# First full version of the one-layer language-model tower: token gather with override rows, complex-scan attention and ternary feed-forward, hand-synchronised over five engines in 16 blocks of 512 tokens

A Trainium2 kernel in raw Bass, reviewed for correctness before it was run.

## The reference

~~~python
import numpy as np
import jax
import jax.numpy as jnp
def _softmax(x, axis=-1):
    return jax.nn.softmax(x, axis=axis)
def _gelu(x):
    return jax.nn.gelu(x, approximate=True)
def _silu(x):
    return jax.nn.silu(x)
def _sigmoid(x):
    return jax.nn.sigmoid(x)
def _layernorm(x, axis=-1, eps=1e-05):
    m = jnp.mean(x, axis=axis, keepdims=True)
    v = jnp.var(x, axis=axis, keepdims=True)
    return (x - m) / jnp.sqrt(v + eps)
def _scatter_add(tgt, idx, src, axis=0):
    return tgt.at[idx].add(src)
def _segment_sum(src, seg, n):
    return jax.ops.segment_sum(src, seg, n)
kernel_name = 'mk_lm_tower_d1_tok_ids2048_r4_72dcc9'
def setup_inputs(seed: int=0):
    np.random.seed(seed)
    _w = jnp.asarray
    def _rec_inputs():
        import jax
        import jax.numpy as jnp
        _rk = jax.random.key(seed)
        x = jax.random.randint(jax.random.fold_in(_rk, 1), (32, 256), 0, 32000, jnp.int32)
        return x
    x = _rec_inputs()
    def _L0_tok_setup():
        import jax, jax.numpy as jnp
        import numpy as np
        VOCAB = 32000
        DIM = 512
        B, S = (8, 1024)
        TOKEN_IDS = np.arange(31996, 32000)
        key = jax.random.key(seed)
        k1, k2, k3 = jax.random.split(key, 3)
        weight = jax.random.normal(k1, (VOCAB, DIM), dtype=jnp.float32) * 0.02
        extra = jax.random.normal(k2, (len(TOKEN_IDS), DIM), dtype=jnp.float32) * 0.02
        input_ids = jax.random.randint(k3, (B, S), 0, VOCAB, dtype=jnp.int32)
        input_ids = input_ids.at[:, :len(TOKEN_IDS)].set(jnp.asarray(TOKEN_IDS, dtype=jnp.int32)[None, :])
        return {'input_ids': input_ids, 'weight': weight, 'extra': extra}
    _L0_tok_all = _L0_tok_setup()
    _L0_tok_in = {k: v for k, v in _L0_tok_all.items() if k in ('weight', 'extra')}
    del _L0_tok_all
    def _L0_attn_setup():
        import jax, jax.numpy as jnp
        import numpy as np
        B, T, C = (4, 1024, 512)
        key = jax.random.key(seed)
        k0, k1, k2, k3 = jax.random.split(key, 4)
        s = 0.02
        x = jax.random.normal(k0, (B, T, C), jnp.float32)
        W_act = jax.random.normal(k1, (C, 2 * C), jnp.float32) * s
        W_val = jax.random.normal(k2, (C, C), jnp.float32) * s
        W_rec = jax.random.normal(k3, (C, 2 * C), jnp.float32) * s
        return {'x': x, 'W_act': W_act, 'W_val': W_val, 'W_rec': W_rec}
    _L0_attn_all = _L0_attn_setup()
    _L0_attn_in = {k: v for k, v in _L0_attn_all.items() if k in ('W_act', 'W_val', 'W_rec')}
    del _L0_attn_all
    def _L0_ffn_setup():
        import jax, jax.numpy as jnp
        import numpy as np
        def ternary_quantize(t, threshold, scale):
            return jnp.where(t > threshold, scale, jnp.where(t < -threshold, -scale, 0.0)).astype(t.dtype)
        key = jax.random.key(seed)
        k1, k2, k3 = jax.random.split(key, 3)
        B, S, D = (4, 1024, 512)
        x = jax.random.normal(k1, (B, S, D), dtype=jnp.float32)
        weight = jax.random.normal(k2, (D, D), dtype=jnp.float32) * 0.02
        rram_variation = jax.random.normal(k3, (D, D), dtype=jnp.float32) * 0.05
        return {'x': x, 'weight': weight, 'rram_variation': rram_variation}
    _L0_ffn_all = _L0_ffn_setup()
    _L0_ffn_in = {k: v for k, v in _L0_ffn_all.items() if k in ('weight', 'rram_variation')}
    del _L0_ffn_all
    return {'x': x, 'L0_tok_weight': _L0_tok_in['weight'], 'L0_tok_extra': _L0_tok_in['extra'], 'L0_attn_W_act': _L0_attn_in['W_act'], 'L0_attn_W_val': _L0_attn_in['W_val'], 'L0_attn_W_rec': _L0_attn_in['W_rec'], 'L0_ffn_weight': _L0_ffn_in['weight'], 'L0_ffn_rram_variation': _L0_ffn_in['rram_variation']}
def reference(x, L0_tok_weight, L0_tok_extra, L0_attn_W_act, L0_attn_W_val, L0_attn_W_rec, L0_ffn_weight, L0_ffn_rram_variation):
    import jax
    import jax.numpy as jnp
    def _L0_tok_ref(input_ids, weight, extra):
        import jax, jax.numpy as jnp
        import numpy as np
        VOCAB = 32000
        DIM = 512
        B, S = (8, 1024)
        TOKEN_IDS = np.arange(31996, 32000)
        n_over = extra.shape[0]
        over_idx = jnp.full((VOCAB,), -1, dtype=jnp.int32).at[jnp.asarray(TOKEN_IDS, dtype=jnp.int32)].set(jnp.arange(n_over, dtype=jnp.int32))
        oi = over_idx[input_ids]
        base = weight[input_ids]
        repl = extra[jnp.clip(oi, 0, n_over - 1)]
        return jnp.where((oi >= 0)[..., None], repl, base)
    def _L0_attn_ref(x, W_act, W_val, W_rec):
        import jax, jax.numpy as jnp
        import numpy as np
        B, T, C = (4, 1024, 512)
        Bx, Tx, Cx = x.shape
        shifted = jnp.concatenate([jnp.zeros_like(x[:, :1]), x[:, :-1]], axis=1)
        ct = jnp.concatenate([shifted, x], axis=-1)
        xv = jax.nn.sigmoid(jax.nn.relu(jnp.einsum('btk,ck->btc', ct, W_act)))
        z = xv.reshape(Bx, Tx, Cx // 2, 2)
        re, im = (z[..., 0], z[..., 1])
        mag = jnp.sqrt(re * re + im * im)
        m = jax.lax.cummax(mag, axis=1)
        re, im = (re / m, im / m)
        def cmul(a, b):
            ar, ai = a
            br, bi = b
            return (ar * br - ai * bi, ar * bi + ai * br)
        re_p, im_p = jax.lax.associative_scan(cmul, (re, im), axis=1)
        kv = jnp.stack([re_p, im_p], axis=-1).reshape(Bx, Tx, Cx)
        r = jax.nn.sigmoid(jax.nn.relu(jnp.einsum('btk,ck->btc', ct, W_rec)))
        return jnp.einsum('btk,ck->btc', kv, W_val) * r ** 4
    def _L0_ffn_ref(x, weight, rram_variation):
        import jax, jax.numpy as jnp
        import numpy as np
        def ternary_quantize(t, threshold, scale):
            return jnp.where(t > threshold, scale, jnp.where(t < -threshold, -scale, 0.0)).astype(t.dtype)
        TH_X, SC_X = (0.33, 0.5)
        TH_W, SC_W = (0.2, 0.6)
        x_q = ternary_quantize(x, TH_X, SC_X)
        w_q = ternary_quantize(weight, TH_W, SC_W)
        w_rram = w_q + rram_variation
        return jnp.einsum('bsd,od->bso', x_q, w_rram)
    h = _L0_tok_ref(x, L0_tok_weight, L0_tok_extra)
    h = h + _L0_attn_ref(_layernorm(h, axis=-1), L0_attn_W_act, L0_attn_W_val, L0_attn_W_rec)
    h = h + _L0_ffn_ref(_layernorm(h, axis=-1), L0_ffn_weight, L0_ffn_rram_variation)
    return h
_drawn_inputs = setup_inputs
def setup_inputs(seed=0):
    import zlib
    import numpy as np
    out = dict(_drawn_inputs(seed))
    spreads = {}
    factors = {'L0_tok_extra': 93.112}
    for name, (base, spread) in spreads.items():
        noise = np.random.default_rng([zlib.crc32(name.encode()), seed]).standard_normal(out[name].shape)
        drawn = base * np.exp(spread * noise) if base else spread * noise
        out[name] = jnp.asarray(drawn.astype(out[name].dtype))
    for name, factor in factors.items():
        out[name] = (out[name] * factor).astype(out[name].dtype)
    return out
~~~

## The kernel

A first version; none has passed the check yet.

The kernel gathers embedding rows from a table with the four override rows appended, then runs two layernorm stages. Weights and activations are split into fp16 high and low parts, so that three fp16 products stand in for an fp32 one. The complex prefix product becomes a running sum of log-moduli and a running sum of angles, rebuilt with Exp and Sin. The second half of block i-1 is interleaved with the first half of block i, on alternating buffers and explicit semaphores, with the first two and last three trips peeled around a loop.

~~~python
from contextlib import ExitStack
import numpy as np
import concourse.bass as bass
from concourse import mybir
ALU = mybir.AluOpType
ACT = mybir.ActivationFunctionType
AX = mybir.AxisListType
F32 = mybir.dt.float32
F16 = mybir.dt.float16
I32 = mybir.dt.int32
P = 128
BATCH, SEQ, DIM, VOCAB, EXTRA = 32, 256, 512, 32000, 4
TOKENS = BATCH * SEQ
BLOCK = 512
NBLK = TOKENS // BLOCK
NSEQ = BLOCK // SEQ
TT = BLOCK // P
KT = DIM // P
PAIRS = KT // 2
SEQ_COLS = SEQ + 2
EPS = 1e-5
X_SCALE = 256.0
KV_SCALE = 2.0 ** 14
W_EXP = 13
EXP_MASK = 0x7F800000
MAGIC = 1.5 * 2.0 ** 23
TWO_PI = float(np.float32(2 * np.pi))
HALF_PI = float(np.float32(np.pi / 2))
PI_IN = 3.1415925
X_THRESHOLD, W_THRESHOLD, W_LEVEL = 0.33, 0.2, 0.6
SD, SA = 14, 9
def is_block(i, n):
    return isinstance(i, int) and i == n
def phase_steps():
    steps, total = np.zeros(SEQ, np.float32), 0.0
    for t in range(SEQ):
        want = ((t + 1) % 8) * np.pi / 4
        if want > np.pi:
            want -= 2 * np.pi
        steps[t] = np.float32(want - total)
        total += float(steps[t])
    return steps
def tower_kernel(nc, x, table, w_act, w_val, w_rec, w_ffn, w_var, steps, out):
    with ExitStack() as ctx:
        def sb(name, shape, dt=F32):
            return ctx.enter_context(nc.sbuf_tensor(name, shape, dt))
        def sem(name):
            return ctx.enter_context(nc.semaphore(name))
        bank = [ctx.enter_context(nc.psum_tensor(f"bank{b}", [P, 512], F32)) for b in range(8)]
        ident = sb("ident", [P, P])
        ident16 = sb("ident16", [P, P], F16)
        step_row = sb("step_row", [P, SEQ])
        half = sb("half", [P, TT])
        half_pi = sb("half_pi", [P, 1])
        wact_t = [sb(f"wact_{n}", [P, 2 * KT, DIM], F16) for n in ("hi", "lo")]
        wrec_t = [sb(f"wrec_{n}", [P, 2 * KT, DIM], F16) for n in ("hi", "lo")]
        wval_t = [sb(f"wval_{n}", [P, KT, DIM], F16) for n in ("hi", "lo")]
        wffn_t = [sb(f"wffn_{n}", [P, KT, DIM], F16) for n in ("hi", "lo")]
        ids_i = sb("ids_i", [TOKENS // P, P], I32)
        ids_f = sb("ids_f", [TOKENS // P, P])
        over = sb("over", [P, TOKENS // P])
        rows = sb("rows", [P, TOKENS // P], I32)
        rows_now = sb("rows_now", [P, 2, TT], I32)
        h = sb("h", [P, 2, TT, DIM])
        h1 = sb("h1", [P, 2, TT, DIM])
        xn = sb("xn", [P, TT, DIM])
        xT = [[sb(f"xT_{n}{b}", [P, KT, NSEQ, SEQ_COLS], F16) for n in ("hi", "lo")] for b in range(2)]
        z = sb("z", [P, PAIRS, 2, BLOCK])
        ab = sb("ab", [P, PAIRS, 2, BLOCK])
        cd = sb("cd", [P, PAIRS, 2, BLOCK])
        kv = [sb(f"kv_{n}", [P, PAIRS, 2, BLOCK], F16) for n in ("hi", "lo")]
        r4 = sb("r4", [P, TT, DIM])
        y = sb("y", [P, TT, DIM])
        below = sb("below", [P, TT, DIM], F16)
        q = sb("q", [P, TT, DIM], F16)
        qT = sb("qT", [P, KT, BLOCK], F16)
        stats = [sb(f"stats{n}", [P, TT, 6]) for n in (1, 2)]
        mv = [sb(f"mv{n}", [P, TT, 2]) for n in (1, 2)]
        ve = [sb(f"ve{n}", [P, TT]) for n in (1, 2)]
        rstd = [sb(f"rstd{n}", [P, TT]) for n in (1, 2)]
        nbias = [sb(f"nbias{n}", [P, TT]) for n in (1, 2)]
        w_stage = sb("w_stage", [P, 4096])
        wact_n = w_stage[:, :].rearrange("p (c k) -> p c k", c=KT)
        wrec_n = h1[:, :, :, :].rearrange("p a t n -> p (a t n)").rearrange("p (c k) -> p c k", c=KT)
        wval_n = w_stage[:, 0:2048].rearrange("p (c k) -> p c k", c=KT)
        wffn_n = w_stage[:, 2048:4096]
        wvar_n = y[:, :, :].rearrange("p c k -> p (c k)")
        level = sb("level", [P, 2048])
        NW = 4
        amax = sb("amax", [P, NW])
        amax_all = sb("amax_all", [P, NW])
        amax_pos = sb("amax_pos", [P, NW])
        pow2 = sb("pow2", [P, NW])
        wscale = sb("wscale", [P, NW])
        unscale = sb("unscale", [P, NW])
        UNSCALE = [2.0 ** -W_EXP / X_SCALE, 2.0 ** -W_EXP / X_SCALE,
                   2.0 ** -W_EXP / KV_SCALE, 2.0 ** -W_EXP * 0.5]
        s_wdma = [sem(f"s_wdma{n}") for n in ("act", "rec", "val", "ffn", "var")]
        s_ids, s_steps = sem("s_ids_loaded"), sem("s_steps_loaded")
        s_const = sem("s_constants")
        s_idsf, s_idsT, s_over, s_rows = sem("s_ids_float"), sem("s_ids_T"), sem("s_over"), sem("s_rows")
        s_idf, s_id16 = sem("s_ident"), sem("s_ident16")
        s_pad = sem("s_xT_zero_cols")
        s_amax, s_amaxall = sem("s_amax"), sem("s_amax_all")
        s_sc = sem("s_scale_steps")
        s_lvl = sem("s_ffn_levels")
        s_wps, s_whi, s_wlo = sem("s_w_transposed"), sem("s_w_hi"), sem("s_w_lo")
        s_now, s_gath = sem("s_rows_now"), sem("s_gathered")
        s_bn = [sem(f"s_bn{n}") for n in (1, 2)]
        s_held = [sem(f"s_wait_carrier_{e}") for e in ("pool", "dve")]
        s_mv = [sem(f"s_mv{n}") for n in (1, 2)]
        s_ve = [sem(f"s_ve{n}") for n in (1, 2)]
        s_rstd = [sem(f"s_rstd{n}") for n in (1, 2)]
        s_nb = [sem(f"s_nbias{n}") for n in (1, 2)]
        s_xn = sem("s_xn")
        s_xps, s_xhi, s_xlo = sem("s_x_transposed"), sem("s_xT_hi"), sem("s_xT_lo")
        s_aps, s_z = sem("s_act_product"), sem("s_z")
        s_sd = [sem(f"s_scan_dve{p}") for p in range(PAIRS)]
        s_sa = [sem(f"s_scan_act{p}") for p in range(PAIRS)]
        s_kvhi, s_kvlo = sem("s_kv_hi"), sem("s_kv_lo")
        s_vps, s_t, s_h1 = sem("s_val_product"), sem("s_val_gated"), sem("s_h1")
        s_y, s_below, s_q = sem("s_y"), sem("s_below"), sem("s_q")
        s_qps, s_qT = sem("s_q_transposed"), sem("s_qT")
        s_rps, s_rsig, s_rmax = sem("s_rec_product"), sem("s_r_sigmoid"), sem("s_r_max")
        s_r2, s_r4 = sem("s_r2"), sem("s_r4")
        s_fps, s_fin, s_out = sem("s_ffn_product"), sem("s_final"), sem("s_stored")
        out_v = out.rearrange("b s d -> (b s) d")
        ACT_W, REC_W, VAL_W, FFN_W = range(NW)
        W_FIRST = {ACT_W: 0, REC_W: 2 * KT, VAL_W: 4 * KT, FFN_W: 5 * KT}
        W_BANKS = {ACT_W: 2 * KT, REC_W: 2 * KT, VAL_W: KT, FFN_W: KT}
        W_DST = {ACT_W: wact_t, REC_W: wrec_t, VAL_W: wval_t, FFN_W: wffn_t}
        W_ALL = 6 * KT
        def w_bank(n):
            return bank[n] if n < 2 * KT else bank[n % 4]
        block = ctx.enter_context(nc.Block())
        def iterations(engine, body):
            body(0, 0, False, True)
            body(1, 1, True, True)
            with engine.Fori(2, NBLK - 2, 2) as i:
                body(i, 0, True, True)
                body(i + 1, 1, True, True)
            body(NBLK - 2, 0, True, True)
            body(NBLK - 1, 1, True, True)
            body(NBLK, 0, True, False)
        @block.sync
        def _(sp):
            sp.dma_start(ids_i[:, :], x.rearrange("b (a p) -> (b a) p", p=P)).then_inc(s_ids, 16)
            sp.dma_start(wact_n.rearrange("p (r two) k -> p r two k", two=2),
                         w_act.rearrange("(r p two) k -> p r two k", p=P, two=2)).then_inc(s_wdma[0], 16)
            sp.dma_start(step_row[:, :], steps[:, :]).then_inc(s_steps, 16)
            sp.dma_start(wrec_n, w_rec.rearrange("(c p) k -> p c k", p=P)).then_inc(s_wdma[1], 16)
            sp.dma_start(wvar_n.rearrange("p (c k) -> p c k", c=KT),
                         w_var.rearrange("(c p) k -> p c k", p=P)).then_inc(s_wdma[4], 16)
            sp.wait_ge(s_wps, 2 * KT)
            sp.wait_ge(s_amax, 1)
            sp.dma_start(wval_n, w_val.rearrange("(c p) k -> p c k", p=P)).then_inc(s_wdma[2], 16)
            sp.dma_start(wffn_n.rearrange("p (c k) -> p c k", c=KT),
                         w_ffn.rearrange("(c p) k -> p c k", p=P)).then_inc(s_wdma[3], 16)
            def store(i, par, second, first):
                if not second:
                    return
                sp.wait_ge(s_fin, 4 * i)
                sp.dma_start(out_v[bass.ds((i - 1) * BLOCK, BLOCK), :].rearrange("(t p) d -> p t d", p=P),
                             h1[:, 1 - par, :, :]).then_inc(s_out, 16)
            iterations(sp, store)
            sp.wait_ge(s_out, 16 * NBLK)
        @block.gpsimd
        def _(pool):
            pool.memset(ident[:, :], 0.0).then_inc(s_idf, 1)
            pool.memset(half[:, :], -0.5).then_inc(s_const, 1)
            pool.wait_ge(s_idf, 1)
            pool.affine_select(out=ident[:, :], in_=ident[:, :], compare_op=ALU.not_equal, fill=1.0,
                               base=0, pattern=[[-1, P]], channel_multiplier=1).then_inc(s_idf, 1)
            pool.wait_ge(s_idf, 2)
            pool.tensor_copy(ident16[:, :], ident[:, :]).then_inc(s_id16, 1)
            def gather(i, par):
                if is_block(i, 0):
                    pool.wait_ge(s_rows, 1)
                pool.tensor_copy(rows_now[:, par, :], rows[:, bass.ds(i * TT, TT)]).then_inc(s_now, 1)
                pool.wait_ge(s_now, i + 1)
                pool.sem_inc(s_held[0], 1)
                for t in range(TT):
                    pool.indirect_dma_start(
                        h[:, par, t, :], None, table,
                        bass.IndirectOffsetOnAxis(ap=rows_now[:, par, t:t + 1], axis=0),
                    ).then_inc(s_gath, 16)
            def inverse_sqrt(n, i):
                pool.wait_ge(s_ve[n], i + 1)
                pool.tensor_tensor(rstd[n][:, :], ve[n][:, :], half[:, :], ALU.pow).then_inc(s_rstd[n], 1)
            def weight_max(w):
                pool.wait_ge(s_amax, w + 1)
                pool.partition_all_reduce(amax_all[:, w:w + 1], amax[:, w:w + 1], P,
                                          bass.bass_isa.ReduceOp.max).then_inc(s_amaxall, 1)
            def body(i, par, second, first):
                if is_block(i, 0):
                    pool.wait_ge(s_const, 1)
                    gather(0, 0)
                    weight_max(ACT_W)
                    inverse_sqrt(0, 0)
                    gather(1, 1)
                    for w in (REC_W, VAL_W, FFN_W):
                        weight_max(w)
                    inverse_sqrt(0, 1)
                    return
                more = not (is_block(i, NBLK - 1) or is_block(i, NBLK))
                if more:
                    pool.wait_ge(s_h1, 4 * i)
                    gather(i + 1, 1 - par)
                inverse_sqrt(1, i - 1)
                if more:
                    inverse_sqrt(0, i + 1)
            iterations(pool, body)
        @block.tensor
        def _(pe):
            def weight_transposes(w, natural):
                for k in range(W_BANKS[w]):
                    n = W_FIRST[w] + k
                    if n >= 2 * KT + 4:
                        pe.wait_ge(s_wlo, n - 3)
                    for c in range(KT):
                        ins = pe.transpose(w_bank(n)[:, c * P:(c + 1) * P], natural(c, k), ident[:, :])
                    ins.then_inc(s_wps, 1)
            def x_slice(par, part, kk, t0, n):
                src = xT[par][part][:, kk % KT, :, :]
                off = 1 if kk < KT else 2
                if t0 is None:
                    return src[:, :, off:off + SEQ]
                return src[:, t0 // SEQ, off + t0 % SEQ:off + t0 % SEQ + n]
            PARTS = ((0, 0), (0, 1), (1, 0))
            def body(i, par, second, first):
                if is_block(i, 0):
                    pe.wait_ge(s_idf, 2)
                    pe.wait_ge(s_idsf, 1)
                    pe.transpose(bank[7][:, 0:TOKENS // P], ids_f[:, :], ident[0:TOKENS // P, 0:TOKENS // P])\
                        .then_inc(s_idsT, 1)
                    pe.wait_ge(s_wdma[0], 16)
                    pe.wait_ge(s_rows, 1)
                    weight_transposes(ACT_W, lambda c, k: wact_n[:, c, k * P:(k + 1) * P])
                    pe.wait_ge(s_wlo, 4)
                if is_block(i, 1):
                    pe.wait_ge(s_wlo, W_ALL)
                if first:
                    for k in range(KT):
                        for t in range(TT):
                            if k == 0:
                                pe.wait_ge(s_xn, 4 * i + t + 1)
                            ins = pe.transpose(bank[k][:, t * P:(t + 1) * P],
                                               xn[:, t, k * P:(k + 1) * P], ident[:, :])
                        ins.then_inc(s_xps, 1)
                    if is_block(i, 0):
                        pe.wait_ge(s_wlo, 2 * KT)
                    pe.wait_ge(s_xhi, 4 * i + 4)
                    pe.wait_ge(s_xlo, 4 * i + 4)
                    for c in range(KT):
                        if is_block(i, 1):
                            pe.wait_ge(s_rsig, c + 1)
                        elif not is_block(i, 0):
                            pe.wait_ge(s_fin, 4 * i - 7 + c)
                        n = 0
                        for k in range(2 * KT):
                            for a, b in PARTS:
                                ins = pe.matmul(bank[4 + c][:, :].rearrange("p (s t) -> p s t", s=NSEQ),
                                                wact_t[a][:, k, c * P:(c + 1) * P],
                                                x_slice(par, b, k, None, 0),
                                                start=(n == 0), stop=(n == 6 * KT - 1))
                                n += 1
                        ins.then_inc(s_aps, 1)
                if second:
                    pe.wait_ge(s_kvhi, 2 * i)
                    pe.wait_ge(s_kvlo, 2 * i)
                    for t in range(TT):
                        n = 0
                        for k in range(KT):
                            for a, b in PARTS:
                                ins = pe.matmul(bank[t][:, :], kv[a][:, k // 2, k % 2, t * P:(t + 1) * P],
                                                wval_t[b][:, k, :], start=(n == 0), stop=(n == 3 * KT - 1))
                                n += 1
                        ins.then_inc(s_vps, 1)
                if is_block(i, 0):
                    pe.wait_ge(s_wdma[1], 16)
                    weight_transposes(REC_W, lambda c, k: wrec_n[:, c, k * P:(k + 1) * P])
                    pe.wait_ge(s_wlo, 4 * KT)
                if first:
                    for t in range(TT):
                        pe.wait_ge(s_z, 4 * i + t + 1)
                        n = 0
                        for k in range(2 * KT):
                            for a, b in PARTS:
                                ins = pe.matmul(bank[4 + t][:, :], x_slice(par, a, k, t * P, P),
                                                wrec_t[b][:, k, :], start=(n == 0), stop=(n == 6 * KT - 1))
                                n += 1
                        ins.then_inc(s_rps, 1)
                if is_block(i, 0):
                    pe.wait_ge(s_wdma[2], 16)
                    weight_transposes(VAL_W, lambda c, k: wval_n[:, c, (k // 2) * 2 * P + k % 2:(k // 2 + 1) * 2 * P:2])
                    pe.wait_ge(s_lvl, 4)
                    weight_transposes(FFN_W, lambda c, k: wvar_n[:, c * DIM + k * P:c * DIM + (k + 1) * P])
                    pe.wait_ge(s_id16, 1)
                if second:
                    for k in range(KT):
                        for t in range(TT):
                            if k == 0:
                                pe.wait_ge(s_q, 4 * i - 4 + t + 1)
                            dst = bank[k // 2][:, :].bitcast(F16)
                            ins = pe.transpose(dst[:, (k % 2) * BLOCK + t * P:(k % 2) * BLOCK + (t + 1) * P],
                                               q[:, t, k * P:(k + 1) * P], ident16[:, :])
                        if k % 2:
                            ins.then_inc(s_qps, 1)
                    for t in range(TT):
                        if first:
                            pe.wait_ge(s_rsig, 4 * i + t + 1)
                        elif t == 0:
                            pe.wait_ge(s_fin, 4 * i - 4)
                        if t == 0:
                            pe.wait_ge(s_qT, 2 * i)
                        n = 0
                        for k in range(KT):
                            for b in (0, 1):
                                ins = pe.matmul(bank[4 + t][:, :], qT[:, k, t * P:(t + 1) * P],
                                                wffn_t[b][:, k, :], start=(n == 0), stop=(n == 2 * KT - 1))
                                n += 1
                        ins.then_inc(s_fps, 1)
            iterations(pe, body)
        @block.scalar
        def _(act):
            def norm(n, i, par, src, dst, done, t):
                act.activation(dst[:, t, :], src[:, par, t, :], ACT.Identity,
                               bias=nbias[n][:, t:t + 1], scale=rstd[n][:, t:t + 1]).then_inc(done, 1)
            def weight_hi(w):
                act.wait_ge(s_sc, 4 * w + 4)
                for k in range(W_BANKS[w]):
                    n = W_FIRST[w] + k
                    act.wait_ge(s_wps, n + 1)
                    act.activation(W_DST[w][0][:, k, :], w_bank(n)[:, :], ACT.Identity,
                                   scale=wscale[:, w:w + 1]).then_inc(s_whi, 1)
            def xn_tiles(i, par):
                act.wait_ge(s_nb[0], i + 1)
                for t in range(TT):
                    norm(0, i, par, h, xn, s_xn, t)
            def body(i, par, second, first):
                if is_block(i, 0):
                    weight_hi(ACT_W)
                    xn_tiles(0, 0)
                if first:
                    for k in range(KT):
                        act.wait_ge(s_xps, 4 * i + k + 1)
                        act.activation(xT[par][0][:, k, :, 2:], bank[k][:, :].rearrange("p (s t) -> p s t", s=NSEQ),
                                       ACT.Copy).then_inc(s_xhi, 1)
                if second:
                    for p in range(PAIRS):
                        act.wait_ge(s_sd[p], SD * i)
                        act.activation(kv[0][:, p, :, :], z[:, p, :, :], ACT.Copy).then_inc(s_kvhi, 1)
                if first:
                    if second:
                        act.wait_ge(s_kvlo, 2 * i)
                    for p in range(PAIRS):
                        for c in range(2):
                            act.wait_ge(s_aps, 4 * i + 2 * p + c + 1)
                            act.activation(z[:, p, c, :], bank[4 + 2 * p + c][:, :], ACT.Sigmoid,
                                           scale=unscale[:, ACT_W:ACT_W + 1]).then_inc(s_z, 1)
                    for p in range(PAIRS):
                        act.wait_ge(s_sd[p], SD * i + 1)
                        act.activation(ab[:, p, :, :], z[:, p, :, :], ACT.Square).then_inc(s_sa[p], 1)
                    for p in range(PAIRS):
                        act.activation(cd[:, p, :, :], z[:, p, :, :], ACT.Ln).then_inc(s_sa[p], 1)
                    for p in range(PAIRS):
                        act.wait_ge(s_sd[p], SD * i + 2)
                        act.activation(ab[:, p, 0, :], ab[:, p, 0, :], ACT.Ln).then_inc(s_sa[p], 1)
                if is_block(i, 0):
                    weight_hi(REC_W)
                if second:
                    act.wait_ge(s_nb[1], i)
                    for t in range(TT):
                        norm(1, i - 1, 1 - par, h1, y, s_y, t)
                if first:
                    for p in range(PAIRS):
                        act.wait_ge(s_sd[p], SD * i + 3)
                        act.activation(cd[:, p, 0, :], cd[:, p, 0, :], ACT.Tanh, scale=0.5).then_inc(s_sa[p], 1)
                    for p in range(PAIRS):
                        act.wait_ge(s_sa[p], SA * i + 4)
                        act.activation(cd[:, p, 0, :], cd[:, p, 0, :], ACT.Arctan).then_inc(s_sa[p], 1)
                    for t in range(TT):
                        if t == 2 and not is_block(i, NBLK - 1):
                            xn_tiles(i + 1, 1 - par)
                        act.wait_ge(s_rps, 4 * i + t + 1)
                        act.activation(r4[:, t, :], bank[4 + t][:, :], ACT.Sigmoid,
                                       scale=unscale[:, REC_W:REC_W + 1]).then_inc(s_rsig, 1)
                if second:
                    for k in range(KT // 2):
                        act.wait_ge(s_qps, 2 * i - 2 + k + 1)
                        act.activation(qT[:, 2 * k:2 * k + 2, :].rearrange("p a b -> p (a b)"),
                                       bank[k][:, :].bitcast(F16), ACT.Copy).then_inc(s_qT, 1)
                if is_block(i, 0):
                    weight_hi(VAL_W)
                    weight_hi(FFN_W)
                if first:
                    act.wait_ge(s_rmax, i + 1)
                    act.activation(r4[:, :, :], r4[:, :, :], ACT.Square).then_inc(s_r2, 1)
                    for p in range(PAIRS):
                        act.wait_ge(s_sd[p], SD * i + 13)
                        act.activation(cd[:, p, 1, :], cd[:, p, 0, :], ACT.Abs).then_inc(s_sa[p], 1)
                    act.wait_ge(s_r2, i + 1)
                    act.activation(r4[:, :, :], r4[:, :, :], ACT.Square).then_inc(s_r4, 1)
                    for p in range(PAIRS):
                        act.activation(z[:, p, 1, :], cd[:, p, 0, :], ACT.Sin).then_inc(s_sa[p], 1)
                        act.wait_ge(s_sa[p], SA * i + 6)
                        act.activation(z[:, p, 0, :], cd[:, p, 1, :], ACT.Sin, bias=half_pi[:, :],
                                       scale=-1.0).then_inc(s_sa[p], 1)
                    for p in range(PAIRS):
                        act.wait_ge(s_sd[p], SD * i + 7)
                        act.activation(ab[:, p, 1, :], ab[:, p, 1, :], ACT.Exp, scale=0.5).then_inc(s_sa[p], 1)
            act.wait_ge(s_const, 2)
            iterations(act, body)
        @block.vector
        def _(dve):
            def scan(p, out_c, out_h, data0, data1, initial, op0, op1):
                for s in range(NSEQ):
                    cols = slice(s * SEQ, (s + 1) * SEQ)
                    dve.tensor_tensor_scan(out_c[:, p, out_h, cols], data0[:, cols],
                                           data1[:, cols] if data1 is not None else step_row[:, :],
                                           initial, op0, op1).then_inc(s_sd[p], 1)
            def norm_stats(n, i, par, src):
                for t in range(TT):
                    dve.bn_stats(stats[n][:, t, :], src[:, par, t, :]).then_inc(s_bn[n], 1)
            def norm_var(n, i, eps_scale):
                dve.wait_ge(s_bn[n], 4 * i + 4)
                dve.sem_inc(s_held[1], 1)
                for t in range(TT):
                    dve.bn_aggr(mv[n][:, t, :], stats[n][:, t, :]).then_inc(s_mv[n], 1)
                dve.wait_ge(s_mv[n], 4 * i + 4)
                dve.tensor_scalar(ve[n][:, :], mv[n][:, :, 1], EPS, eps_scale, ALU.add, ALU.mult)\
                    .then_inc(s_ve[n], 1)
            def norm_bias(n, i):
                dve.wait_ge(s_rstd[n], i + 1)
                dve.scalar_tensor_tensor(nbias[n][:, :], mv[n][:, :, 0], -1.0, rstd[n][:, :],
                                         ALU.mult, ALU.mult).then_inc(s_nb[n], 1)
            def weight_scale(w):
                one = slice(w, w + 1)
                dve.wait_ge(s_amaxall, w + 1)
                dve.tensor_scalar(amax_pos[:, one], amax_all[:, one], 1e-30, None, ALU.max).then_inc(s_sc, 1)
                dve.wait_ge(s_sc, 4 * w + 1)
                dve.tensor_scalar(pow2[:, one].bitcast(I32), amax_pos[:, one].bitcast(I32), EXP_MASK, None,
                                  ALU.bitwise_and).then_inc(s_sc, 1)
                dve.wait_ge(s_sc, 4 * w + 2)
                dve.tensor_scalar(wscale[:, one].bitcast(I32), pow2[:, one].bitcast(I32), -1.0,
                                  float((2 * 127 + W_EXP) << 23), ALU.mult, ALU.add).then_inc(s_sc, 1)
                dve.tensor_scalar(unscale[:, one], pow2[:, one], UNSCALE[w], None, ALU.mult).then_inc(s_sc, 1)
                dve.wait_ge(s_sc, 4 * w + 4)
            def weight_lo(w):
                for k in range(W_BANKS[w]):
                    n = W_FIRST[w] + k
                    dve.wait_ge(s_whi, n + 1)
                    dve.scalar_tensor_tensor(W_DST[w][1][:, k, :], w_bank(n)[:, :], wscale[:, w:w + 1],
                                             W_DST[w][0][:, k, :], ALU.mult, ALU.subtract).then_inc(s_wlo, 1)
            def weight_amax(w, src):
                dve.tensor_reduce(amax[:, w:w + 1], src, AX.X, ALU.max,
                                  apply_absolute_value=True).then_inc(s_amax, 1)
            def product_start(p, i):
                dve.wait_ge(s_z, 4 * i + 2 * p + 2)
                dve.tensor_scalar(z[:, p, :, :], z[:, p, :, :], 0.5, None, ALU.max).then_inc(s_sd[p], 1)
            def product_square(p, i):
                dve.wait_ge(s_sa[p], SA * i + 1)
                dve.tensor_tensor(ab[:, p, 0, :], ab[:, p, 0, :], ab[:, p, 1, :], ALU.add).then_inc(s_sd[p], 1)
            def product_modulus(p, i):
                dve.wait_ge(s_sa[p], SA * i + 2)
                dve.tensor_tensor(cd[:, p, 0, :], cd[:, p, 1, :], cd[:, p, 0, :], ALU.subtract)\
                    .then_inc(s_sd[p], 1)
                dve.wait_ge(s_sa[p], SA * i + 3)
                scan(p, ab, 1, ab[:, p, 0, :], ab[:, p, 0, :], -1e30, ALU.max, ALU.max)
                dve.wait_ge(s_sd[p], SD * i + 5)
                scan(p, ab, 1, ab[:, p, 0, :], ab[:, p, 1, :], 0.0, ALU.add, ALU.subtract)
            def product_angle(i):
                for p in range(PAIRS):
                    dve.wait_ge(s_sa[p], SA * i + 5)
                    scan(p, cd, 1, cd[:, p, 0, :], None, 0.0, ALU.add, ALU.add)
                for p in range(PAIRS):
                    dve.wait_ge(s_sd[p], SD * i + 9)
                    dve.tensor_scalar(cd[:, p, 0, :], cd[:, p, 1, :], 1 / TWO_PI, MAGIC, ALU.mult, ALU.add)\
                        .then_inc(s_sd[p], 1)
                for p in range(PAIRS):
                    dve.wait_ge(s_sd[p], SD * i + 10)
                    dve.tensor_scalar(cd[:, p, 0, :], cd[:, p, 0, :], MAGIC, -TWO_PI, ALU.subtract, ALU.mult)\
                        .then_inc(s_sd[p], 1)
                for p in range(PAIRS):
                    dve.wait_ge(s_sd[p], SD * i + 11)
                    dve.tensor_tensor(cd[:, p, 0, :], cd[:, p, 0, :], cd[:, p, 1, :], ALU.add)\
                        .then_inc(s_sd[p], 1)
                for p in range(PAIRS):
                    dve.wait_ge(s_sd[p], SD * i + 12)
                    dve.tensor_scalar(cd[:, p, 0, :], cd[:, p, 0, :], PI_IN, -PI_IN, ALU.min, ALU.max)\
                        .then_inc(s_sd[p], 1)
            def body(i, par, second, first):
                more = not (is_block(i, NBLK - 1) or is_block(i, NBLK))
                if is_block(i, 0):
                    dve.memset(half_pi[:, :], HALF_PI).then_inc(s_const, 1)
                    for b in range(2):
                        for part in range(2):
                            dve.memset(xT[b][part][:, :, :, 0:2], 0.0).then_inc(s_pad, 1)
                    dve.wait_ge(s_ids, 16)
                    dve.tensor_copy(ids_f[:, :], ids_i[:, :]).then_inc(s_idsf, 1)
                    dve.wait_ge(s_idsT, 1)
                    dve.tensor_scalar(over[:, :], bank[7][:, 0:TOKENS // P], float(VOCAB - EXTRA), float(EXTRA),
                                      ALU.is_ge, ALU.mult).then_inc(s_over, 1)
                    dve.wait_ge(s_over, 1)
                    dve.tensor_tensor(rows[:, :], bank[7][:, 0:TOKENS // P], over[:, :], ALU.add)\
                        .then_inc(s_rows, 1)
                    dve.wait_ge(s_wdma[0], 16)
                    weight_amax(ACT_W, w_stage[:, :])
                    weight_scale(ACT_W)
                    dve.wait_ge(s_gath, 64)
                    norm_stats(0, 0, 0, h)
                    norm_var(0, 0, X_SCALE ** -2)
                    norm_bias(0, 0)
                    weight_lo(ACT_W)
                if first:
                    for k in range(KT):
                        dve.wait_ge(s_xhi, 4 * i + k + 1)
                        dve.tensor_tensor(xT[par][1][:, k, :, 2:],
                                          bank[k][:, :].rearrange("p (s t) -> p s t", s=NSEQ),
                                          xT[par][0][:, k, :, 2:], ALU.subtract).then_inc(s_xlo, 1)
                if is_block(i, 0):
                    dve.wait_ge(s_wdma[1], 16)
                    weight_amax(REC_W, h1[:, :, :, :].rearrange("p a t n -> p (a t n)"))
                    weight_scale(REC_W)
                if second:
                    for p in range(PAIRS):
                        dve.wait_ge(s_sa[p], SA * i)
                        for c in range(2):
                            ins = dve.scalar_tensor_tensor(z[:, p, c, :], ab[:, p, 1, :], KV_SCALE, z[:, p, c, :],
                                                           ALU.mult, ALU.mult)
                        ins.then_inc(s_sd[p], 1)
                    for p in range(PAIRS):
                        dve.wait_ge(s_kvhi, 2 * i - 2 + p + 1)
                        dve.tensor_tensor(kv[1][:, p, :, :], z[:, p, :, :], kv[0][:, p, :, :], ALU.subtract)\
                            .then_inc(s_kvlo, 1)
                if first:
                    for p in range(PAIRS):
                        product_start(p, i)
                    for p in range(PAIRS):
                        product_square(p, i)
                if is_block(i, 0):
                    weight_lo(REC_W)
                if first:
                    product_modulus(0, i)
                if second:
                    if not is_block(i, 1):
                        dve.wait_ge(s_out, 16 * i - 32)
                    dve.wait_ge(s_r4, i)
                    for t in range(TT):
                        dve.wait_ge(s_vps, 4 * i - 4 + t + 1)
                        dve.scalar_tensor_tensor(h1[:, 1 - par, t, :], bank[t][:, :], unscale[:, VAL_W:VAL_W + 1],
                                                 r4[:, t, :], ALU.mult, ALU.mult).then_inc(s_t, 1)
                        dve.wait_ge(s_t, 4 * i - 4 + t + 1)
                        dve.tensor_tensor(h1[:, 1 - par, t, :], h1[:, 1 - par, t, :], h[:, 1 - par, t, :], ALU.add)\
                            .then_inc(s_h1, 1)
                        dve.wait_ge(s_h1, 4 * i - 4 + t + 1)
                        dve.bn_stats(stats[1][:, t, :], h1[:, 1 - par, t, :]).then_inc(s_bn[1], 1)
                    norm_var(1, i - 1, 1.0)
                    norm_bias(1, i - 1)
                if first:
                    product_modulus(1, i)
                if second:
                    for t in range(TT):
                        dve.wait_ge(s_y, 4 * i - 4 + t + 1)
                        dve.tensor_scalar(below[:, t, :], y[:, t, :], -X_THRESHOLD, None, ALU.is_lt)\
                            .then_inc(s_below, 1)
                        dve.wait_ge(s_below, 4 * i - 4 + t + 1)
                        dve.scalar_tensor_tensor(q[:, t, :], y[:, t, :], X_THRESHOLD, below[:, t, :],
                                                 ALU.is_gt, ALU.subtract).then_inc(s_q, 1)
                if is_block(i, 0):
                    dve.wait_ge(s_wdma[3], 16)
                    dve.wait_ge(s_wdma[4], 16)
                    dve.tensor_scalar(level[:, :], wffn_n, W_THRESHOLD, W_LEVEL, ALU.is_gt, ALU.mult)\
                        .then_inc(s_lvl, 1)
                    dve.wait_ge(s_lvl, 1)
                    dve.tensor_tensor(wvar_n, wvar_n, level[:, :], ALU.add).then_inc(s_lvl, 1)
                    dve.wait_ge(s_lvl, 2)
                    dve.tensor_scalar(level[:, :], wffn_n, -W_THRESHOLD, -W_LEVEL, ALU.is_lt, ALU.mult)\
                        .then_inc(s_lvl, 1)
                    dve.wait_ge(s_lvl, 3)
                    dve.tensor_tensor(wvar_n, wvar_n, level[:, :], ALU.add).then_inc(s_lvl, 1)
                    dve.wait_ge(s_wdma[2], 16)
                    weight_amax(VAL_W, w_stage[:, 0:2048])
                    dve.wait_ge(s_lvl, 4)
                    weight_amax(FFN_W, wvar_n)
                    weight_scale(VAL_W)
                    weight_scale(FFN_W)
                if first and more:
                    dve.wait_ge(s_gath, 64 * i + 128)
                    norm_stats(0, i + 1, 1 - par, h)
                    norm_var(0, i + 1, X_SCALE ** -2)
                    norm_bias(0, i + 1)
                if first:
                    if is_block(i, 0):
                        dve.wait_ge(s_steps, 16)
                    product_angle(i)
                    dve.wait_ge(s_rsig, 4 * i + 4)
                    dve.tensor_scalar(r4[:, :, :], r4[:, :, :], 0.5, None, ALU.max).then_inc(s_rmax, 1)
                if is_block(i, 0):
                    weight_lo(VAL_W)
                    weight_lo(FFN_W)
                if second:
                    for t in range(TT):
                        dve.wait_ge(s_fps, 4 * i - 4 + t + 1)
                        dve.scalar_tensor_tensor(h1[:, 1 - par, t, :], bank[4 + t][:, :], unscale[:, FFN_W:FFN_W + 1],
                                                 h1[:, 1 - par, t, :], ALU.mult, ALU.add).then_inc(s_fin, 1)
            iterations(dve, body)
def kernel(x, L0_tok_weight, L0_tok_extra, L0_attn_W_act, L0_attn_W_val, L0_attn_W_rec, L0_ffn_weight,
           L0_ffn_rram_variation):
    import concourse.bacc as bacc
    from concourse.bass_utils import run_bass_kernel_spmd
    arrays = {
        "ids": np.ascontiguousarray(x),
        "table": np.concatenate([np.asarray(L0_tok_weight), np.asarray(L0_tok_extra)], axis=0),
        "w_act": np.ascontiguousarray(L0_attn_W_act),
        "w_val": np.ascontiguousarray(L0_attn_W_val),
        "w_rec": np.ascontiguousarray(L0_attn_W_rec),
        "w_ffn": np.ascontiguousarray(L0_ffn_weight),
        "w_var": np.ascontiguousarray(L0_ffn_rram_variation),
        "steps": np.ascontiguousarray(np.broadcast_to(phase_steps(), (P, SEQ))),
    }
    nc = bacc.Bacc("TRN2", target_bir_lowering=False, num_devices=1)
    args = [nc.dram_tensor(name, a.shape, mybir.dt.from_np(a.dtype), kind="ExternalInput").ap()
            for name, a in arrays.items()]
    out = nc.dram_tensor("out", (BATCH, SEQ, DIM), F32, kind="ExternalOutput").ap()
    tower_kernel(nc, *args, out)
    result = run_bass_kernel_spmd(nc, [arrays], core_ids=[0])
    return result.results[0]["out"]
~~~

## The check

The check is the build for the chip, then a run in the instruction-level simulator with its race detector on. The run must end, and the outputs must be finite and agree with the reference within bounds. The ways it can end:

A. it passes
B. a data race: two accesses to the same memory (SBUF, PSUM or DRAM) that nothing orders, a PSUM bank conflict among them
C. a semaphore race: a wait that different increments can meet, or an increment or clear that is not ordered with a wait and can change what the wait sees
D. deadlock or hang: instructions wait on each other for ever, whether the build finds the cycle, the simulator stops, or the run times out
E. NaN or inf turns up in an output or on the way
F. wrong values: finite, but they differ from the reference by more than the check allows
G. a read of memory that was never written or still holds another tile's data, or an access out of bounds
H. the build refuses the kernel: no space, an operand or instruction that the hardware rules do not allow, or a check of the builder such as low-precision accumulation
I. the chip stops the program with an error

## The review, before the run

**Space.** SBUF comes to about 192 KiB per partition against roughly 208 usable. PSUM uses all eight banks. About 65 semaphores are declared.

**PSUM, closed.**
- Banks 0-3 carry x transposes, val product, then q transposes. PE waits on `s_xhi`/`s_xlo` at `4 * i + 4`, then `s_q`, then `s_qT`.
- Banks 4-7 carry act product, rec product, then FFN. The guards are `s_fin, 4 * i - 7 + c`, `s_z` and `s_rsig`. The first is block i-2's read of bank 4+c.
- Weight banks are reused behind `s_wlo, n - 3`. The ids in bank 7 are released by `s_rows`.
- ACT and DVE never share a bank: every low part waits for its high part.

**Counts, closed.** DVE's per-pair steps are 1+1+1+2+2+2+4, plus 1 in the next trip, which is `SD = 14`. ACT's are 9 = `SA`. `s_sc` advances by 4 per weight and `s_wps` reaches 24. The peeled trips 0, 1, 14, 15, 16 and the loop over 2..13 cover every block. Walking trips 0, 1 and 16 through all engines finds no cycle.

**Reuse, closed.** `xn`, `xT`, `kv`, `q`, `qT`, `y`, `r4` and `rstd` are each released through a later wait. The `xT` zero columns have no wait on `s_pad`, but DVE completes in order and PE waits on the later `s_xlo`. Staging in `h1`, `y` and `w_stage` is drained before reuse.

**Gather, closed.** Four DMAs share `s_gath`, but DVE waits for the whole group. The next group is issued only after `s_h1, 4 * i` (or `s_ve` for block 1), both later than that wait.

**Layouts and numerics, closed.** The even/odd channel split of `w_act` matches the stride-2 slice of `w_val`. Shifted reads start at zero column 1. The angle is π/4 + arctan(tanh(½ ln(im/re))), clamped inside π. KV at 2^14 and x at 256 fit fp16. The exponent arithmetic uses multiples of 2^23, exact in fp32. Reads of unwritten memory: none found.

**Doubtful: `s_out`, the least trusted place.** SP's trip j stores block j-1 after `sp.wait_ge(s_fin, 4 * i)` and never waits for the preceding store. Before overwriting an `h1` slot, DVE does `dve.wait_ge(s_out, 16 * i - 32)`.

At i=3 this asks for 16, meaning the trip-1 store of block 0. The trip-2 store of block 1 starts once `s_fin` reaches 8, at the end of DVE's trip 2. DVE's only `s_out` wait before that was for 0.

So both stores can be outstanding at DVE's trip 3, each adding 16 to one counter. The threshold 16 can be met by parts of both, while the first still reads `h1[:, 0]`. The same holds at every later trip.

The Trainium skill's page "DMA: Bandwidth & Descriptors" says that completion is not FIFO per issuing engine, and asks for one semaphore per in-flight slot. Transfer time makes a bad outcome unlikely in one run, but no line orders the stores. One semaphore per `h1` slot, or SP waiting for the previous store, would close it.

**Doubtful: `s_const`.** `pool.memset(half[:, :], -0.5)` and `dve.memset(half_pi[:, :], HALF_PI)` each add 1, unordered. ACT's wait for 2 is sound. `pool.wait_ge(s_const, 1)` can be met by DVE's increment alone. The data is safe anyway: Pool's `s_idf >= 2` wait covers the later affine_select, if in-order completion on Pool is accepted. The wait itself is still ambiguous.

**Build.** Pow on Pool, `partition_all_reduce`, the fp16 bitcast of a PSUM bank and register-valued waits are plausible but unproved here.

Chances: A 24%, B 8%, C 51%, D 3%, E 2%, F 3%, G 1%, H 7%, I 1%.

Forecast: C.

## The result

The version failed with a semaphore race.

~~~text
SemaphoreRace: DVE (I-3630) waits for semaphore $163 s_stored >= 16, which can be met by SP (I-62) (incremented it to 16) and also by SP (I-79) (incremented it to 32): on hardware the wait may pass after either.
~~~

## The repair

A later version passed the same check. Against the failing version:

~~~diff
--- before.py
+++ after.py
@@ -123,7 +123,8 @@
         s_qps, s_qT = sem("s_q_transposed"), sem("s_qT")
         s_rps, s_rsig, s_rmax = sem("s_rec_product"), sem("s_r_sigmoid"), sem("s_r_max")
         s_r2, s_r4 = sem("s_r2"), sem("s_r4")
-        s_fps, s_fin, s_out = sem("s_ffn_product"), sem("s_final"), sem("s_stored")
+        s_fps, s_fin = sem("s_ffn_product"), sem("s_final")
+        s_out = [sem(f"s_stored{b}") for b in range(2)]
         out_v = out.rearrange("b s d -> (b s) d")
         ACT_W, REC_W, VAL_W, FFN_W = range(NW)
         W_FIRST = {ACT_W: 0, REC_W: 2 * KT, VAL_W: 4 * KT, FFN_W: 5 * KT}
@@ -161,9 +162,10 @@
                     return
                 sp.wait_ge(s_fin, 4 * i)
                 sp.dma_start(out_v[bass.ds((i - 1) * BLOCK, BLOCK), :].rearrange("(t p) d -> p t d", p=P),
-                             h1[:, 1 - par, :, :]).then_inc(s_out, 16)
+                             h1[:, 1 - par, :, :]).then_inc(s_out[1 - par], 16)
             iterations(sp, store)
-            sp.wait_ge(s_out, 16 * NBLK)
+            for b in range(2):
+                sp.wait_ge(s_out[b], 8 * NBLK)
         @block.gpsimd
         def _(pool):
             pool.memset(ident[:, :], 0.0).then_inc(s_idf, 1)
@@ -544,7 +546,7 @@
                     product_modulus(0, i)
                 if second:
                     if not is_block(i, 1):
-                        dve.wait_ge(s_out, 16 * i - 32)
+                        dve.wait_ge(s_out[1 - par], 8 * i - (8 if par else 16))
                     dve.wait_ge(s_r4, i)
                     for t in range(TT):
                         dve.wait_ge(s_vps, 4 * i - 4 + t + 1)
~~~

## Why

**The fault.** All 16 output stores count on one semaphore, `s_out`, named `s_stored` in the message:

`h1[:, 1 - par, :, :]).then_inc(s_out, 16)`

Before overwriting an `h1` slot, DVE waits on that shared count:

`dve.wait_ge(s_out, 16 * i - 32)`

The arithmetic assumes that the stores finish in the order of issue. No line makes them do so. SP only executes `sp.wait_ge(s_fin, 4 * i)` before each store and never waits for the store before.

**Order of events.**
- SP trip 1 (`par` 1) waits for `s_fin` 4 and stores block 0 from slot 0.
- DVE trip 2 waits for `s_out` at 16 * 2 - 32 = 0, which holds at once. It writes slot 1 and raises `s_fin` to 8.
- SP trip 2 (`par` 0) sees 8 and stores block 1 from slot 1. The store of block 0 may still be in flight.
- DVE trip 3 (`par` 1) is about to overwrite slot 0. It waits for 16 * 3 - 32 = 16, meant as "block 0 is stored".

Among DVE's waits on `s_out` only i = 3 gives the threshold 16, so `DVE (I-3630)` is that wait. In the simulated run the trip 1 store took the count to 16 and the trip 2 store to 32. These are the message's `SP (I-62)` and `SP (I-79)`. Nothing orders the second store's increment after the first's or after the wait, so either may be the one that lets DVE through. The same pattern recurs later: at trip 4, DVE waits for 32 while the stores of trips 2 and 3 may both be open.

**The repair.** `s_out = [sem(f"s_stored{b}") for b in range(2)]` gives each `h1` slot its own counter, and the store now increments `s_out[1 - par]`. DVE waits on the same slot's counter for `8 * i - (8 if par else 16)`.

Slot 0 is stored on odd trips. At i = 3 the wait is for 16, the trip 1 store; at i = 15 it is for 112, the seven stores of trips 1 to 13. Slot 1 is stored on even trips. At i = 2 the wait is for 0, at i = 4 for 16, at i = 16 for 112, again seven stores.

The next store on slot 0 after trip 1 is that of trip 3. SP issues it only when `s_fin` reaches 12, which DVE raises after its own trip 3 wait. So at each wait every store that could add to that counter is one the wait needs. This is a cure and not a silencing: the wait now names the store that read the slot, and stores of different slots may still overlap.

SP's closing loop, `sp.wait_ge(s_out[b], 8 * NBLK)`, follows from the split: eight stores of 16 per slot make 128. The shortened line `s_fps, s_fin = sem("s_ffn_product"), sem("s_final")` is bookkeeping only. The diff has no unrelated lines.

**Not settled.** The message shows an ordering that is missing, not that bytes were overwritten. Making SP wait for the previous store before issuing the next would also order the increments, at the cost of their overlap (not run).

## On a chip

It could do harm: if increments of the trip 2 store help to meet the wait for 16, DVE may overwrite `h1[:, 0]` while the store of block 0 still reads it, and wrong rows may then reach `out` without an error. This rests on the code and on the Trainium skill's "DMA: Bandwidth & Descriptors" page, which says that the engines of one DMA each add their own 1, that completion is not FIFO per issuing engine, and that two DMAs sharing a semaphore have let a wait pass early on trn2. How often it would happen here, with the whole of DVE's trip 2 between the `s_fin` that releases the store of block 0 and the wait, is not shown.

## The review in hindsight

The review forecast C and named the wait, the threshold and both stores that the tool then reported. The deciding step was to look for the earlier DVE wait that would have held back the second store, and to find that "DVE's only `s_out` wait before that was for 0". Its first suggested remedy, one semaphore per `h1` slot, is the repair that passed.

One doubt was left too strong. On `s_const` it ended with "The wait itself is still ambiguous", although it had just argued that, if Pool completes in order, its earlier `s_idf >= 2` wait covers Pool's own memset, whose increment then comes before this wait. If that increment has already landed, a wait for 1 is met on arrival, whoever else adds to the count. The later version keeps those lines and passed, so the check does not object to them.

The build doubts over pow on Pool, `partition_all_reduce`, the fp16 bitcast of a PSUM bank and register-valued waits were also closed by that pass. "Transfer time makes a bad outcome unlikely in one run" was stated without a number from the code or a page.

## What to carry to other kernels

When a double-buffered store or load signals on one semaphore, count for each wait how many DMAs can be outstanding at that moment. If a later DMA can be issued before an earlier one is known to have landed, a threshold that asks for the earlier one alone no longer says which of them has landed. Give each buffer slot its own semaphore, recompute the threshold per slot at the first, second and last trips, and check that the slot's next DMA cannot be issued until the wait has passed. Where several DMAs share a counter, check that the wait asks for the whole group and that the next group is issued only after that wait, as holds for `s_gath` here.
